# A change to a kernel

A Trainium2 kernel in raw Bass. Each change is traced through the code before it is run; then its result is given, and at the end why.

## The inputs

The reference program's inputs, by name, type and shape:

~~~text
x: float32 [625, 512]
src: int32 [20000]
dst: int32 [20000]
edge_type_3: int32 [20000]
node_type_3: int32 [625]
L0_gnn_W_rel: float32 [3, 512, 512]
L0_gnn_b_rel: float32 [3, 512]
L0_gnn_W_self: float32 [3, 512, 512]
L0_gnn_b_self: float32 [3, 512]
L0_ffn_ln_g: float32 [512]
L0_ffn_ln_b: float32 [512]
L0_ffn_wg_group: float32 [512, 4]
L0_ffn_wg_inner: float32 [4, 512, 8]
L0_ffn_W1: float32 [4, 8, 512, 64]
L0_ffn_b1: float32 [4, 8, 64]
L0_ffn_W2: float32 [4, 8, 64, 512]
L0_ffn_b2: float32 [4, 8, 512]
L0_ffn_gln_g: float32 [4, 512]
L0_ffn_gln_b: float32 [4, 512]
L1_gnn_W1l: float32 [512, 512]
L1_gnn_b1l: float32 [512]
L1_gnn_W1r: float32 [512, 512]
L1_gnn_W2l: float32 [512, 512]
L1_gnn_b2l: float32 [512]
L1_gnn_W2r: float32 [512, 512]
L1_gnn_ln1_w: float32 [512]
L1_gnn_ln1_b: float32 [512]
L1_gnn_ln2_w: float32 [512]
L1_gnn_ln2_b: float32 [512]
L1_ffn_ln_g: float32 [512]
L1_ffn_ln_b: float32 [512]
L1_ffn_w_r: float32 [8, 512]
L1_ffn_b_r: float32 [8]
L1_ffn_W1: float32 [8, 512, 2048]
L1_ffn_b1: float32 [8, 2048]
L1_ffn_W2: float32 [8, 2048, 512]
L1_ffn_b2: float32 [8, 512]
~~~

## The kernel

This version passes the check below. Parts that the changes do not touch are left out, as marked.

~~~python
from contextlib import ExitStack
import numpy as np
import concourse.bass as bass
from concourse import mybir
F32 = mybir.dt.float32
F32R = mybir.dt.float32r
F16 = mybir.dt.float16
I32 = mybir.dt.int32
U32 = mybir.dt.uint32
U16 = mybir.dt.uint16
ALU = mybir.AluOpType
ACT = mybir.ActivationFunctionType
AX = mybir.AxisListType
N = 625
D = 512
NT, TP = 5, 125
NP2 = N + 1
HALF = [(0, 314), (314, 312)]
KD = D // 128
E = 20000
ET = E // TP
UNR = 4
EG = ET // UNR
NR = 3
CW = NR * TP
SUB = [(0, 63), (63, 62)]
NS = NT * len(SUB)
FLAGS = [(0, 3), (3, 6), (6, 9), (9, 10)]
G0, E0 = 4, 8
NX = 8
DH = 2048
SLOTS = 256
NI = 12
assert NI >= (2 * N + NX * (SLOTS - 1)) // SLOTS
EPS = 1e-5
NEG = -3.0e38
HU = 1024
STATIC = 36
PER_ITEM = 16
RING = 4
PARTS = [(0, 3), (3, 5)]
WORK, ACC = {}, {}
# ... lines 43 to 53 left out
LN = {n: i for i, n in enumerate(["x0", "x1", "z", "g0", "g1", "g2", "g3", "x2", "c1", "c2", "x3", "w0"])}
LN_OUT = {n: i for i, n in enumerate([n for n in LN if n[0] != "g"])}
def unit_end(k):
    if k < 3:
        return "work", WORK["Y"] + 5 * (k + 1)
    if k < 6:
        return "work", WORK["SELF"] + 5 * (k - 2)
    if k < 14:
        kind, g = [("h", 0), ("h", 1), ("o", 0), ("h", 2), ("o", 1), ("h", 3), ("o", 2), ("o", 3)][k - 6]
        return ("work", WORK["FF"] + 16 * (g + 1)) if kind == "h" else ("acc", ACC["MOE"] + 5 * (g + 1))
    return [("acc", ACC["C1"] + 5), ("work", WORK["C1"] + 5),
            ("acc", ACC["C2"] + 5), ("work", WORK["C2"] + 5)][k - 14]
def gnn_moe(nc, x_in, ids_in, ntype_in, rows_in, wstat, wmoe, gate_in, b1_0, b2_0, glnb_in,
            rb_in, b1_1, b2_1, out):
    with ExitStack() as ctx:
        def sb(name, shape, dt=F32):
            return ctx.enter_context(nc.sbuf_tensor(name, shape, dt))
        sems = {}
        def sem(name):
            if name not in sems:
                sems[name] = ctx.enter_context(nc.semaphore(name))
            return sems[name]
        X = sb("X", [TP, NT, D])
        U = sb("U", [128, NT, D])
        Z = sb("Z", [128, NT, D])
        HB = sb("HB", [128, NT, D])
        rows = sb("rows", [TP, 6, D])
        raw = sb("raw", [128, RING, HU])
        wsp = sb("wsp", [128, RING, 2, HU], F32R)
        XT = sb("XT", [128, 2, KD, NP2], F32R)
        BIGW = 2 * NR * NT * D + 2 * NT * CW
        BIG = sb("BIG", [128, BIGW], F32R)
# ... lines 86 to 104 left out
        LGT = sb("LGT", [TP, NT, 5, 8])
# ... lines 106 to 113 left out
        rbt = sb("rbt", [TP, NX])
        rdeg = sb("rdeg", [TP, NT])
        cum = sb("cum", [128, 3, NX])
        one8 = sb("one8", [128, 10])
        i12 = sb("i12", [1, NI])
        itf = sb("itf", [1, NI])
        items = sb("items", [1, NI + 1], I32)
        spanf = sb("spanf", [1, 4, NS])
        spans = sb("spans", [1, 3, NS], I32)
        stepno = sb("stepno", [1, EG])
        gsl = sb("gsl", [TP, NT, 4])
        gcur = sb("gcur", [TP, NT, 2])
        sid = sb("sid", [128, 2])
        gs = sb("gs", [128, 2, 2])
        gsum = sb("gsum", [128, 2])
        def flat(t):
            return t[:, :, :].rearrange("p a b -> p (a b)")
        def big(p, off, *shape):
            n = int(np.prod(shape))
            names = list("abcde"[:len(shape)])
            pat = f"p ({' '.join(names)}) -> p {' '.join(names)}"
            return BIG[0:p, off:off + n].rearrange(pat, **dict(zip(names, shape)))
        Y = big(TP, 0, 2, NR * NT, D)
        AC = [big(TP, 2 * NR * NT * D, 2, NT, CW),
              XT[0:TP, :, :, :].rearrange("p a b n -> p (a b n)")[:, 0:2 * NT * CW]
              .rearrange("p (a b n) -> p a b n", a=2, b=NT)]
        HT = big(128, 0, 2, 2, KD, NP2)
        o = 4 * KD * NP2
        IW = big(32, o, 2, NP2)
        o += 2 * NP2
        SEL = big(32, o, 16, 128)
# ... lines 145 to 147 left out
        XS = big(TP, 0, 2, NT, D)
        AT = big(TP, 2 * NT * D, 2, NT, NP2)
        AG = big(128, 2 * NT * D + 2 * NT * NP2, 2, KD, NP2)
        o = 2 * NT * D
        XC = big(128, o, 2, KD, SLOTS)
        o += 2 * KD * SLOTS
        S = big(TP, o, NT, SLOTS)
        o += NT * SLOTS
        HD = big(128, o, 2, 2, 2, SLOTS)
        o += 8 * SLOTS
        ST = big(128, o, 2, N)
        o += 2 * N
        YS = big(128, o, 2, 2, D)
        assert o + 4 * D <= BIGW
        zf, uf, hf = flat(Z), flat(U), flat(HB)
# ... lines 163 to 180 left out
        dg = [hf[0:TP, 500 * i:500 * i + 500].rearrange("p (a n) -> p a n", a=4) for i in range(2)]
        gsb = hf[0:TP, 1040:1080].rearrange("p (a n) -> p a n", a=NT)
        eq1 = hf[0:TP, 1080:1120].rearrange("p (a n) -> p a n", a=NT)
        cbase = hf[0:128, 1120:1128]
        marked = uf[0:1, 0:800].rearrange("p (a c n) -> p a c n", a=2, c=NS)
        present = uf[0:1, 1024:1424].rearrange("p (c n) -> p c n", c=NS)
        ele = hf[0:1, 1400:1400 + NI * NX].rearrange("p (a n) -> p a n", a=NI)
        gsv = hf[0:TP, 1130:1170].rearrange("p (a n) -> p a n", a=NT)
        tri = hf[0:TP, 1200:1263].bitcast(F16)[:, 0:TP]
        sel16 = hf[0:TP, 1270:1290].bitcast(F16).rearrange("p (a n) -> p a n", a=NT)
        stmp, junk = hf[:, 0:N], hf[:, N:2 * N]
        s1 = hf[0:TP, 1250:1250 + NT * SLOTS].rearrange("p (a n) -> p a n", a=NT)
        hid = zf[:, 0:1024].rearrange("p (b c s) -> p b c s", b=2, c=2)
        ysf = zf[:, 1024:2048].rearrange("p (a n) -> p a n", a=2)
        siota = rows[:, 5, 0:SLOTS]
        ps = [ctx.enter_context(nc.psum_tensor(f"bank{i}", [128, 512], F32)) for i in range(8)]
# ... lines 197 to 200 left out
        raw_in = [sem(f"raw_landed{i}") for i in range(RING)]
        weight_hi, weight_lo = sem("weight_hi"), sem("weight_lo")
# ... lines 203 to 218 left out
        sel_ready, diag_ready, items_ready = sem("sel_ready"), sem("diag_ready"), sem("items_ready")
        route_ready, s_ready, st_ready = sem("route_ready"), sem("s_ready"), sem("st_ready")
        xc_full, xc_hi, xc_lo = sem("xc_full"), sem("xc_hi"), sem("xc_lo")
        h_full, hid_done, hd_hi, hd_lo = sem("h_full"), sem("hid_done"), sem("hd_hi"), sem("hd_lo")
        w2_used, o_full, ys_done, ys_hi, ys_lo = (sem("w2_used"), sem("o_full"), sem("ys_done"),
                                                  sem("ys_hi"), sem("ys_lo"))
        sc_full, sc_added = sem("scattered"), sem("scatter_added")
        out_done = sem("out_landed")
        block = ctx.enter_context(nc.Block())
        def bank_w(k):
            return ps[5 + k % 3]
        @block.sync
        def _(sp):
            sp.dma_start(X[:, :, :], x_in).then_inc(x_in_s, 16)
            sp.dma_start(ids, ids_in).then_inc(ids_in_s, 16)
            for n in range(STATIC):
                if n >= RING:
                    sp.wait_ge(weight_lo, n - RING + 1)
                sp.dma_start(raw[:, n % RING, :], wstat[n]).then_inc(raw_in[n % RING], 16)
            sp.wait_ge(items_ready, 1)
            n_items = sp.value_load(items[0:1, NI:NI + 1], min_val=1, max_val=NI)
            with sp.Fori(0, n_items) as i:
                e = sp.value_load(items[0:1, bass.ds(i, 1)], min_val=0, max_val=NX - 1)
                for k in range(PER_ITEM):
                    sp.wait_ge(weight_lo, i * PER_ITEM + (STATIC + k - RING + 1))
                    sp.dma_start(raw[:, k % RING, :],
                                 wmoe[bass.ds(e, 1), k].rearrange("a p n -> (a p) n")
                                 ).then_inc(raw_in[k % RING], 16)
            sp.wait_ge(sc_added, n_items * NT + NT)
            sp.dma_start(out, X[:, :, :]).then_inc(out_done, 16)
            sp.wait_ge(out_done, 16)
        @block.gpsimd
        def _(pool):
            def io(o_, pattern, mul):
                pool.iota(o_, pattern, base=0, channel_multiplier=mul,
                          allow_small_or_imprecise_dtypes=True).then_inc(iotas, 1)
            io(mk[:, :], [[1, 128]], -1)
            io(iota[:, :], [[1, 16]], 0)
            io(mk64[:, :], [[1, 2], [0, 64]], -1)
            io(kg[:, 0, :], [[-8, G0]], 1)
            io(iok, [[1, 1880]], 0)
            io(i12[:, :], [[1, NI]], 0)
            io(sid[:, :], [[128, 2]], 1)
            pool.iota(stepno[:, :], [[1, EG]], base=1, channel_multiplier=0,
                      allow_small_or_imprecise_dtypes=True).then_inc(iotas, 1)
            def lo(slot):
                pool.tensor_tensor(wsp[:, slot, 1, :], raw[:, slot, :],
                                   wsp[:, slot, 0, :].bitcast(F32), ALU.subtract).then_inc(weight_lo, 1)
            for n in range(STATIC):
                pool.wait_ge(weight_hi, n + 1)
                lo(n % RING)
            pool.wait_ge(rows_free, 4)
            io(siota, [[1, SLOTS]], 0)
            pool.wait_ge(items_ready, 1)
            n_items = pool.value_load(items[0:1, NI:NI + 1], min_val=1, max_val=NI)
            with pool.Fori(0, n_items) as i:
                for k in range(PER_ITEM):
                    pool.wait_ge(weight_hi, i * PER_ITEM + (STATIC + k + 1))
                    lo(k % RING)
        @block.scalar
        def _(act):
            def rows_load(dst0, src0, n, sem_):
                for r in range(n):
                    act.dma_start(rows[:, dst0 + r, :],
                                  rows_in[src0 + r:src0 + r + 1, :].partition_broadcast(TP)
                                  .rearrange("p a n -> p (a n)")).then_inc(sem_, 16)
# ... lines 285 to 290 left out
            rows_load(0, 0, 6, rows_in_s[0])
            def copy(dst, src, sem_):
                act.activation(dst, src, ACT.Copy).then_inc(sem_, 1)
            def hi_unit(k):
                if k >= STATIC // 2:
                    return
                for n in (2 * k, 2 * k + 1):
                    act.wait_ge(raw_in[n % RING], 16 * (n // RING + 1))
                    if k >= 2:
                        kind, v = unit_end(k - 2)
                        act.wait_ge(work_full if kind == "work" else acc_full, v)
                    copy(wsp[:, n % RING, 0, :], raw[:, n % RING, :], weight_hi)
            def norm(name):
                act.wait_ge(ln_mom, LN[name] + 1)
                act.activation(std[:, :], mv[:, :, 1], ACT.Sqrt, bias=epst[:, 0:1]).then_inc(ln_std, 1)
            def transposed(name):
                k = WORK[name]
                for dk in range(KD):
                    for a, b in PARTS:
                        act.wait_ge(work_full, k + 1)
                        copy(XT[:, 0, dk, TP * a:TP * b], bank_w(k)[:, 0:TP * (b - a)], xt_hi)
                        k += 1
            def split_rows(s):
                for j in range(NT):
                    act.wait_ge(xs_src, NT * s + j + 1)
                    copy(XS[:, 0, j, :], (U, U, Z)[s][0:TP, j, :], xs_hi)
            def aggregated(name, s):
                k = WORK[name]
                for dk in range(KD):
                    for c0, w in HALF:
                        act.wait_ge(work_full, k + 1)
                        copy(AG[:, 0, dk, c0:c0 + w], bank_w(k)[:, 0:w], ag_hi)
                        k += 1
            def gate_exp(s):
                act.wait_ge(ex_in, s + 1)
                act.activation(ex[:, :, :], ex[:, :, :], ACT.Exp).then_inc(ex_out, 1)
# ... lines 327 to 356 left out
            def hidden(g):
                for s in range(8):
                    cc, (c0, w) = s // 2, HALF[s % 2]
                    k = WORK["FF"] + 16 * g + 2 * s
                    q = 8 * g + s
                    act.wait_ge(work_full, k + 1)
                    if q >= 2:
                        act.wait_ge(f2_done, q - 1)
                    act.activation(f1[q % 2][:, 0:w], bank_w(k)[:, 0:w], ACT.Relu,
                                   bias=b1c[:, 4 * g + cc:4 * g + cc + 1]).then_inc(relu_done, 1)
                    act.wait_ge(f2_done, q + 1)
                    copy(HT[:, g % 2, 0, cc, c0:c0 + w], f2[q % 2][:, 0:w], ht_hi)
# ... lines 369 to 409 left out
            gate_exp(1)
            act.wait_ge(items_ready, 1)
            act.wait_ge(work_drained, WORK["END"])
            def hi_item(i, k):
                act.wait_ge(raw_in[k % RING], i * (16 * PER_ITEM // RING)
                            + 16 * ((STATIC + k) // RING + 1))
                used(i, k - RING)
                copy(wsp[:, k % RING, 0, :], raw[:, k % RING, :], weight_hi)
            def used(i, k):
                kind, q = ORDER[k % PER_ITEM]
                d = k // PER_ITEM
                if kind == "h":
                    act.wait_ge(h_full, i * 16 + (16 * d + 2 * q + 2))
                elif q < 7:
                    act.wait_ge(w2_used, i * 7 + (7 * d + q + 1))
                else:
                    act.wait_ge(o_full, i * 2 + (2 * d + 2))
            for n in range(RING):
                act.wait_ge(raw_in[n], 16 * ((STATIC + n) // RING + 1))
                copy(wsp[:, n, 0, :], raw[:, n, :], weight_hi)
            n_items = act.value_load(items[0:1, NI:NI + 1], min_val=1, max_val=NI)
            with act.Fori(0, n_items) as i:
                e = act.value_load(items[0:1, bass.ds(i, 1)], min_val=0, max_val=NX - 1)
                for dk in range(KD):
                    act.wait_ge(xc_full, i * KD + (dk + 1))
                    copy(XC[:, 0, dk, :], ps[6 + dk % 2][:, 0:SLOTS], xc_hi)
                for m, (kind, q) in enumerate(ORDER):
                    if kind == "h":
                        for f in range(2):
                            n = 2 * q + f
                            act.wait_ge(h_full, i * 16 + (n + 1))
                            if n >= 4:
                                act.wait_ge(hd_lo, i * 16 + (n - 3))
                            act.activation(hid[:, q % 2, f, :], ps[2 + n % 4][:, 0:SLOTS], ACT.Gelu,
                                           bias=b1e[:, bass.ds(e * 16 + n, 1)]).then_inc(hid_done, 1)
                            act.wait_ge(hid_done, i * 16 + (n + 1))
                            copy(HD[:, q % 2, 0, f, :], hid[:, q % 2, f, :], hd_hi)
                    if m >= 1 and m - 1 + RING < PER_ITEM:
                        hi_item(i, m - 1 + RING)
                for h in range(2):
                    act.wait_ge(ys_done, i * 2 + (h + 1))
                    copy(YS[:, 0, h, :], ysf[:, h, :], ys_hi)
                with act.If(i < n_items - 1):
                    for k in range(PER_ITEM, PER_ITEM + RING):
                        hi_item(i, k)
        @block.tensor
        def _(pe):
            w = [0]
            a = [0]
            def work():
                k = w[0]
                if k >= 3:
                    pe.wait_ge(work_drained, k - 2)
                w[0] += 1
                return bank_w(k)
            def acc(j):
                if a[0] >= NT:
                    pe.wait_ge(acc_drained, a[0] - NT + 1)
                a[0] += 1
                return ps[j]
            def three(o_, terms, start, stop):
                last = None
                for n, (lh, ll, rh, rl) in enumerate(terms):
                    for m, (l, r) in enumerate([(lh, rh), (lh, rl), (ll, rh)]):
                        last = pe.matmul(o_, l, r, start=start and n == 0 and m == 0,
                                         stop=stop and n == len(terms) - 1 and m == 2)
                return last
            def weights(k):
                pe.wait_ge(weight_lo, 2 * k + 2)
            def wpart(k, kc, part, c0=0, cw=D):
                return wsp[:, (2 * k) % RING + kc // 2, part, (kc % 2) * D + c0:(kc % 2) * D + c0 + cw]
            def transpose(name, src):
                assert w[0] == WORK[name]
                for dk in range(KD):
                    for t0, t1 in PARTS:
                        b = work()
                        for j in range(t0, t1):
                            last = pe.transpose(b[:, TP * (j - t0):TP * (j - t0 + 1)],
                                                src[0:TP, j, 128 * dk:128 * dk + 128], ident[0:TP, 0:TP])
                        last.then_inc(work_full, 1)
            def rows_by(o_, src, j, k):
                return three(o_, [(src[:, 0, kc, TP * j:TP * j + TP], src[:, 1, kc, TP * j:TP * j + TP],
                                   wpart(k, kc, 0), wpart(k, kc, 1)) for kc in range(KD)], True, True)
            def small(name, c0, n, stride):
                assert w[0] == WORK[name]
                b = work()
                for j in range(NT):
                    for kc in range(KD):
                        for part in range(2):
                            last = pe.matmul(b[0:TP, stride * j:stride * j + n],
                                             XT[:, part, kc, TP * j:TP * j + TP].bitcast(F32),
                                             gw[:, kc, c0:c0 + n], start=kc == 0 and part == 0,
                                             stop=kc == KD - 1 and part == 1)
                last.then_inc(work_full, 1)
            pe.nop().then_inc(oh_used, UNR + ET)
            pe.wait_ge(consts_ready, 1)
            pe.wait_ge(ln_out, NT)
# ... lines 507 to 523 left out
            def messages(c):
                if c == 0:
                    pe.wait_ge(y_lo, NR * NT)
                pe.wait_ge(acc_drained, NT * (c + 1))
                three(work()[0:TP, :],
                      [(AC[c % 2][:, 0, j, TP * r:TP * r + TP], AC[c % 2][:, 1, j, TP * r:TP * r + TP],
                        Y[:, 0, NT * r + j, :], Y[:, 1, NT * r + j, :])
                       for r in range(NR) for j in range(NT)], True, True).then_inc(work_full, 1)
# ... lines 532 to 588 left out
            def second(g, k):
                weights(k)
                pe.wait_ge(ht_lo, 8 * (g + 1))
                for j in range(NT):
                    sl = slice(TP * j, TP * j + TP)
                    b = acc(j)[0:TP, :]
                    three(b, [(HT[:, g % 2, 0, cc, sl], HT[:, g % 2, 1, cc, sl], wpart(k, cc, 0),
                               wpart(k, cc, 1)) for cc in range(KD)], True, False)
                    three(b, [(IW[:, 0, sl], IW[:, 1, sl], B2[:, 0, g, :], B2[:, 1, g, :])],
                          False, True).then_inc(acc_full, 1)
# ... lines 599 to 614 left out
            for i in range(NT):
                terms = [(part, j) for part in range(2) for j in range(NT)]
                for n, (part, j) in enumerate(terms):
                    last = pe.matmul(b[0:TP, i:i + 1], AT[:, part, j, TP * i:TP * i + TP].bitcast(F32),
                                     ones[:, 0:1], start=n == 0, stop=n == len(terms) - 1)
            last.then_inc(work_full, 1)
            def conv(s, k):
                pe.wait_ge(xs_lo, NT * (s + 1))
# ... lines 623 to 649 left out
            for j in range(NT):
                last = pe.matmul(b[:, 64:72], ones_h[:, :], sel16[:, j, :], start=j == 0, stop=j == NT - 1)
            last.then_inc(work_full, 1)
            for t0, t1 in PARTS:
                b = work()
                for j in range(t0, t1):
                    last = pe.transpose(b[0:NX, TP * (j - t0):TP * (j - t0 + 1)], gat[:, j, 0, :],
                                        ident[0:TP, 0:TP])
                last.then_inc(work_full, 1)
            pe.wait_ge(bt_in[1], 16)
            pe.wait_ge(work_drained, WORK["FB"])
# ... lines 661 to 665 left out
                pe.matmul(work()[:, 0:4 * TP], ones[:, :], dg[j % 2].rearrange("p a n -> p (a n)"),
                          start=True, stop=True).then_inc(work_full, 1)
            assert w[0] == WORK["END"] and a[0] == ACC["END"]
            pe.wait_ge(work_drained, WORK["END"])
            pe.wait_ge(acc_drained, ACC["END"])
            n_items = pe.value_load(items[0:1, NI:NI + 1], min_val=1, max_val=NI)
            with pe.Fori(0, n_items) as i:
                pe.wait_ge(s_ready, i + 1)
                for dk in range(KD):
                    if dk < 2:
                        pe.wait_ge(sc_added, i * NT + NT)
                    else:
                        pe.wait_ge(xc_lo, i * KD + (dk - 1))
                    for j in range(NT):
                        for part in range(2):
                            last = pe.matmul(ps[6 + dk % 2][:, 0:SLOTS],
                                             XS[:, part, j, 128 * dk:128 * dk + 128], S[:, j, :],
                                             start=j == 0 and part == 0, stop=j == NT - 1 and part == 1)
                    last.then_inc(xc_full, 1)
                pe.wait_ge(xc_lo, i * KD + KD)
                for m, (kind, q) in enumerate(ORDER):
                    pe.wait_ge(weight_lo, i * PER_ITEM + (STATIC + m + 1))
                    wh = wsp[:, m % RING, 0, :].rearrange("p (a n) -> p a n", a=KD if kind == "h" else 2)
                    wl = wsp[:, m % RING, 1, :].rearrange("p (a n) -> p a n", a=KD if kind == "h" else 2)
                    if kind == "h":
                        for f in range(2):
                            n = 2 * q + f
                            if n >= 4:
                                pe.wait_ge(hid_done, i * 16 + (n - 3))
                            three(ps[2 + n % 4][:, 0:SLOTS],
                                  [(wh[:, kc, 128 * f:128 * f + 128], wl[:, kc, 128 * f:128 * f + 128],
                                    XC[:, 0, kc, :], XC[:, 1, kc, :]) for kc in range(KD)],
                                  True, True).then_inc(h_full, 1)
                    else:
                        pe.wait_ge(hd_lo, i * 16 + (2 * q + 2))
                        for h in range(2):
                            hs = slice(128 * h, 128 * h + 128)
                            last = three(ps[h][:, :],
                                         [(HD[:, q % 2, 0, f, hs], HD[:, q % 2, 1, f, hs],
                                           wh[:, f, :], wl[:, f, :]) for f in range(2)], q == 0, q == 7)
                            if q == 7:
                                last.then_inc(o_full, 1)
                        if q < 7:
                            last.then_inc(w2_used, 1)
                pe.wait_ge(st_ready, i + 1)
                pe.wait_ge(ys_lo, i * 2 + 2)
                for j in range(NT):
                    if j >= 2:
                        pe.wait_ge(sc_added, i * NT + (NT + j - 1))
                    for h in range(2):
                        for part in range(2):
                            last = pe.matmul(ps[6 + j % 2][0:TP, :], ST[:, h, TP * j:TP * j + TP],
                                             YS[:, part, h, :], start=h == 0 and part == 0,
                                             stop=h == 1 and part == 1)
                    last.then_inc(sc_full, 1)
        @block.vector
        def _(dve):
            steps = [0]
            def did(ins):
                ins.then_inc(step, 1)
                steps[0] += 1
            def settle():
                dve.wait_ge(step, steps[0])
            def minus(dst, src, hi, sem_=None):
                ins = dve.tensor_tensor(dst, src, hi.bitcast(F32), ALU.subtract)
                if sem_ is None:
                    did(ins)
                else:
                    ins.then_inc(sem_, 1)
            def moments(name, src):
                for j in range(NT):
                    did(dve.bn_stats(stats[:, j, :], src[0:TP, j, :]))
                settle()
                for j in range(NT):
                    ins = dve.bn_aggr(mv[:, j, :], stats[:, j, :])
                    if j < NT - 1:
                        did(ins)
                ins.then_inc(ln_mom, 1)
                dve.wait_ge(ln_std, LN[name] + 1)
                did(dve.reciprocal(rs[:, :], std[:, :]))
                settle()
            def norm(name, src, dst):
                moments(name, src)
                for j in range(NT):
                    dve.tensor_scalar(dst[0:TP, j, :], src[0:TP, j, :], mv[:, j, 0:1], rs[:, j:j + 1],
                                      ALU.subtract, ALU.mult).then_inc(ln_out, 1)
                dve.wait_ge(ln_out, NT * (LN_OUT[name] + 1))
            xt_n = [0]
            def transposed(name):
                k = WORK[name]
                for dk in range(KD):
                    for t0, t1 in PARTS:
                        xt_n[0] += 1
                        dve.wait_ge(work_full, k + 1)
                        dve.wait_ge(xt_hi, xt_n[0])
                        sl = slice(TP * t0, TP * t1)
                        minus(XT[:, 1, dk, sl], bank_w(k)[:, 0:TP * (t1 - t0)], XT[:, 0, dk, sl],
                              work_drained)
                        k += 1
            def gates(n, s):
# ... lines 766 to 776 left out
                dve.tensor_tensor(ex[:, :, 0:n], v8[:, :, 0:n, 1], v8[:, :, 0:n, 0],
                                  ALU.subtract).then_inc(ex_in, 1)
                settle()
                did(dve.tensor_copy(idxf[:, :, 0:n, :], i8[:, :, 0:n, 0:2]))
# ... lines 781 to 792 left out
                    settle()
                    did(dve.tensor_tensor(o_[:, :, 0:n, :], o_[:, :, 0:n, :],
                                          p12[:, :, 0:n, c:c + 1].to_broadcast(shape), ALU.mult))
                settle()
                did(dve.tensor_tensor(gat[:, :, 0:n, :], gat[:, :, 0:n, :], eqt[:, :, 0:n, :], ALU.add))
                settle()
            dve.nop().then_inc(sc_added, NT)
            dve.nop().then_inc(oh_ready, ET)
            dve.wait_ge(iotas, 8)
            did(dve.tensor_scalar(ident[:, :], mk[:, :], 0.0, None, ALU.is_equal))
            did(dve.memset(ones[:, :], 1.0))
            did(dve.memset(one8[:, :], 1.0))
            did(dve.memset(ones_h[:, :], 1.0))
# ... lines 806 to 817 left out
            settle()
            dve.nop().then_inc(consts_ready, 1)
            dve.wait_ge(x_in_s, 16)
            norm("x0", X, U)
# ... lines 822 to 830 left out
            def y_low(n):
                dve.wait_ge(y_hi, n + 1)
                minus(Y[:, 1, n, :], ytmp[n % 3], Y[:, 0, n, :], y_lo)
# ... lines 834 to 850 left out
            settle()
            dve.nop().then_inc(flags_ready, 1)
            did(dve.scalar_tensor_tensor(ek, etype, float(N), ek, ALU.mult, ALU.add))
            for n, (c0, c1) in enumerate(FLAGS):
# ... lines 855 to 898 left out
            def residual(c):
                k = WORK["AGG"] + c
                dve.wait_ge(work_full, k + 1)
                dve.tensor_tensor(HB[0:TP, c, :], bank_w(k)[0:TP, :], HB[0:TP, c, :],
                                  ALU.add).then_inc(work_drained, 1)
                dve.wait_ge(work_drained, k + 1)
                did(dve.scalar_tensor_tensor(X[:, c, :], HB[0:TP, c, :], 0.0, X[:, c, :],
                                             ALU.max, ALU.add))
# ... lines 907 to 1114 left out
            dve.wait_ge(xs_src, 3 * NT)
            dve.nop().then_inc(z_done, 1)
            dve.nop().then_inc(rows_free, 1)
            for j in range(NT):
                dve.wait_ge(xs_hi, 2 * NT + j + 1)
# ... lines 1120 to 1135 left out
            settle()
            dve.nop().then_inc(sel_ready, 1)
            k = WORK["POS"]
            dve.wait_ge(work_full, k + 1)
# ... lines 1140 to 1148 left out
            did(dve.tensor_tensor(cbase, cum[:, 2, :], cum[:, 1, :], ALU.subtract))
            si = [1, NI, NX]
            did(dve.tensor_tensor(ele[:, :, :], cum[0:1, 2, :].unsqueeze(1).to_broadcast(si),
                                  i12[:, :].unsqueeze(2).to_broadcast(si), ALU.is_le))
            settle()
            did(dve.tensor_reduce(itf[:, :], ele[:, :, :], AX.X, ALU.add))
            settle()
            did(dve.tensor_scalar(itf[:, :], itf[:, :], float(NX - 1), None, ALU.min))
            settle()
            did(dve.tensor_copy(items[:, NI:NI + 1], cum[0:1, 2, NX - 1:NX]))
            settle()
            dve.tensor_copy(items[:, 0:NI], itf[:, :]).then_inc(items_ready, 1)
            did(dve.tensor_scalar(cbase, cbase, float(SLOTS), None, ALU.mult))
            settle()
# ... lines 1163 to 1200 left out
            def s_first(j):
                return dve.tensor_scalar(s1[:, j, :], siota, gcur[:, j, 0:1], None, ALU.is_equal)
            def s_second(j):
                return dve.scalar_tensor_tensor(S[:, j, :], siota, gcur[:, j, 1:2], s1[:, j, :],
                                                ALU.is_equal, ALU.add)
            dve.wait_ge(iotas, 9)
            for j in range(NT):
                did(s_first(j))
            settle()
            for j in range(NT):
                ins = s_second(j)
            ins.then_inc(s_ready, 1)
            dve.wait_ge(items_ready, 1)
            n_items = dve.value_load(items[0:1, NI:NI + 1], min_val=1, max_val=NI)
            with dve.Fori(0, n_items) as i:
                for dk in range(KD):
                    dve.wait_ge(xc_full, i * KD + (dk + 1))
                    dve.wait_ge(xc_hi, i * KD + (dk + 1))
                    minus(XC[:, 1, dk, :], ps[6 + dk % 2][:, 0:SLOTS], XC[:, 0, dk, :], xc_lo)
                def loop_did(ins):
                    ins.then_inc(loop, 1)
                def hidden_low(q):
                    for f in range(2):
                        n = 2 * q + f
                        dve.wait_ge(hd_hi, i * 16 + (n + 1))
                        minus(HD[:, q % 2, 1, f, :], hid[:, q % 2, f, :], HD[:, q % 2, 0, f, :], hd_lo)
                def at(n):
                    dve.wait_ge(loop, i * CHAIN + n)
                hidden_low(0)
                n = 0
                for h in range(2):
                    loop_did(dve.tensor_scalar(stmp, R4[:, 0, :], sid[:, h:h + 1], None, ALU.is_equal))
                    n += 1
                    at(n)
                    loop_did(dve.scalar_tensor_tensor(ST[:, h, :], R4[:, 1, :], sid[:, h:h + 1], stmp,
                                                      ALU.is_equal, ALU.add))
                    n += 1
                    for c in range(2):
                        loop_did(dve.scalar_tensor_tensor(junk, R4[:, c, :], sid[:, h:h + 1],
                                                          R4[:, 2 + c, :], ALU.is_equal, ALU.mult,
                                                          accum_out=gs[:, h, c:c + 1]))
                        n += 1
                        at(n)
                    hidden_low(1 + h)
                dve.tensor_tensor(gsum[:, :], gs[:, :, 0], gs[:, :, 1], ALU.add).then_inc(st_ready, 1)
                loop_did(dve.tensor_scalar(sid[:, :], sid[:, :], float(SLOTS), None, ALU.add))
                n += 1
                hidden_low(3)
                loop_did(dve.tensor_scalar(gcur[:, :, :], gcur[:, :, :], -float(SLOTS), None, ALU.add))
                n += 1
                at(n)
                for j in range(NT):
                    loop_did(s_first(j))
                    n += 1
                hidden_low(4)
                at(n)
                for j in range(NT):
                    ins = s_second(j)
                ins.then_inc(s_ready, 1)
                for q in range(5, 8):
                    hidden_low(q)
                dve.wait_ge(st_ready, i + 1)
                for h in range(2):
                    dve.wait_ge(o_full, i * 2 + (h + 1))
                    dve.tensor_scalar(ysf[:, h, :], ps[h][:, :], gsum[:, h:h + 1], None,
                                      ALU.mult).then_inc(ys_done, 1)
                for h in range(2):
                    dve.wait_ge(ys_hi, i * 2 + (h + 1))
                    minus(YS[:, 1, h, :], ysf[:, h, :], YS[:, 0, h, :], ys_lo)
                for j in range(NT):
                    dve.wait_ge(sc_full, i * NT + (j + 1))
                    dve.tensor_tensor(X[:, j, :], ps[6 + j % 2][0:TP, :], X[:, j, :],
                                      ALU.add).then_inc(sc_added, 1)
                assert n == CHAIN
CHAIN = 15
ORDER = [("h", 0)] + [u for q in range(1, 8) for u in (("h", q), ("o", q - 1))] + [("o", 7)]
def kernel(**inputs):
    import numpy as _np
    import concourse.bacc as _bacc
    from concourse import mybir as _mybir
    from concourse.bass_utils import run_bass_kernel_spmd as _run
    a = {k: _np.asarray(v) for k, v in inputs.items()}
    def unit(m):
        return m.reshape(2, 2, 128, 512).transpose(0, 2, 1, 3).reshape(2, 128, HU)
    def w1_0(g):
        return unit(a["L0_ffn_W1"][g].transpose(1, 0, 2).reshape(D, D))
    def w2_0(g):
        return unit(a["L0_ffn_W2"][g].reshape(D, D))
    units = [unit(a["L0_gnn_W_rel"][r]) for r in range(3)] + [unit(a["L0_gnn_W_self"][t]) for t in range(3)]
    units += [w1_0(0), w1_0(1), w2_0(0), w1_0(2), w2_0(1), w1_0(3), w2_0(2), w2_0(3)]
    units += [unit(a[n].T) for n in ("L1_gnn_W1l", "L1_gnn_W1r", "L1_gnn_W2l", "L1_gnn_W2r")]
    w1 = a["L1_ffn_W1"].reshape(NX, KD, 128, 8, 256).transpose(0, 3, 2, 1, 4).reshape(NX, 8, 128, HU)
    w2 = a["L1_ffn_W2"].reshape(NX, 8, 2, 128, D).transpose(0, 1, 3, 2, 4).reshape(NX, 8, 128, HU)
    wmoe = _np.stack([(w1 if kind == "h" else w2)[:, q] for kind, q in ORDER], 1)
    gate = _np.concatenate([a["L0_ffn_wg_group"], a["L0_ffn_wg_inner"].transpose(1, 0, 2).reshape(D, 32),
                            a["L1_ffn_w_r"].T], 1).reshape(KD, 128, 44).transpose(1, 0, 2)
    rows = [a["L0_gnn_b_rel"], a["L0_gnn_b_self"], a["L0_ffn_ln_g"][None], a["L0_ffn_ln_b"][None],
            a["L0_ffn_gln_g"]]
    rows += [a[n][None] for n in ("L1_gnn_b1l", "L1_gnn_ln1_w", "L1_gnn_ln1_b", "L1_gnn_b2l",
                                  "L1_gnn_ln2_w", "L1_gnn_ln2_b", "L1_ffn_ln_g", "L1_ffn_ln_b")]
    ids = _np.stack([a["src"], a["dst"], a["edge_type_3"]]).reshape(3, ET, TP).transpose(2, 0, 1)
    arrays = {
        "x": a["x"].reshape(NT, TP, D).transpose(1, 0, 2), "ids": ids,
        "ntype": a["node_type_3"].reshape(NT, TP).T, "rows": _np.concatenate(rows),
        "wstat": _np.concatenate(units), "wmoe": wmoe, "gate": gate,
        "b1_0": a["L0_ffn_b1"].reshape(16, 128).T, "b2_0": a["L0_ffn_b2"].reshape(32, D),
        "glnb": a["L0_ffn_gln_b"], "rb": a["L1_ffn_b_r"][None],
        "b1_1": a["L1_ffn_b1"].reshape(NX * 16, 128).T, "b2_1": a["L1_ffn_b2"],
    }
    arrays = {f"in_{k}": _np.ascontiguousarray(v) for k, v in arrays.items()}
    nc = _bacc.Bacc("TRN2", target_bir_lowering=False, num_devices=1)
    args = [nc.dram_tensor(k, v.shape, _mybir.dt.from_np(v.dtype), kind="ExternalInput").ap()
            for k, v in arrays.items()]
    args.append(nc.dram_tensor("out_x", (TP, NT, D), _mybir.dt.float32, kind="ExternalOutput").ap())
    gnn_moe(nc, *args)
    r = _run(nc, [arrays], core_ids=[0])
    return _np.ascontiguousarray(r.results[0]["out_x"].transpose(1, 0, 2).reshape(N, D))
~~~

## The check

Each version is built for the chip and then run in the instruction-level simulator with its race detector on. The run must end, and the outputs must be finite and agree with the reference within bounds. A version can fail by a data race, a semaphore race, a deadlock, NaN or inf, wrong values, a read of memory that it has not written, or a refusal by the build. The simulator fills memory that was never written with NaN and refuses most reads of bytes that still belong to an earlier tile.

## Change 1, to the kernel above

~~~diff
--- before.py
+++ after.py
@@ -117,7 +117,7 @@
         one8 = sb("one8", [128, 10])
         i12 = sb("i12", [1, NI])
         itf = sb("itf", [1, NI])
-        items = sb("items", [1, NI + 1], I32)
+        items = sb("items", [1, 2 * NI + 1], I32)
         spanf = sb("spanf", [1, 4, NS])
         spans = sb("spans", [1, 3, NS], I32)
         stepno = sb("stepno", [1, EG])
@@ -184,7 +184,10 @@
         cbase = hf[0:128, 1120:1128]
         marked = uf[0:1, 0:800].rearrange("p (a c n) -> p a c n", a=2, c=NS)
         present = uf[0:1, 1024:1424].rearrange("p (c n) -> p c n", c=NS)
-        ele = hf[0:1, 1400:1400 + NI * NX].rearrange("p (a n) -> p a n", a=NI)
+        ele, ele2 = [hf[0:1, 1400 + NI * NX * i:1400 + NI * NX * (i + 1)].rearrange("p (a n) -> p a n", a=NI)
+                     for i in range(2)]
+        ends2 = hf[0:1, 1630:1630 + NI]
+        ends, lims = hf[0:1, 1600:1600 + NX], hf[0:1, 1610:1610 + NI]
         gsv = hf[0:TP, 1130:1170].rearrange("p (a n) -> p a n", a=NT)
         tri = hf[0:TP, 1200:1263].bitcast(F16)[:, 0:TP]
         sel16 = hf[0:TP, 1270:1290].bitcast(F16).rearrange("p (a n) -> p a n", a=NT)
@@ -244,6 +247,9 @@
                     sp.dma_start(raw[:, k % RING, :],
                                  wmoe[bass.ds(e, 1), k].rearrange("a p n -> (a p) n")
                                  ).then_inc(raw_in[k % RING], 16)
+            for k in range(RING):
+                sp.wait_ge(weight_lo, n_items * PER_ITEM + (STATIC + k - RING + 1))
+                sp.dma_start(raw[:, k, :], wmoe[0, k]).then_inc(raw_in[k], 16)
             sp.wait_ge(sc_added, n_items * NT + NT)
             sp.dma_start(out, X[:, :, :]).then_inc(out_done, 16)
             sp.wait_ge(out_done, 16)
@@ -424,15 +430,17 @@
                     act.wait_ge(w2_used, i * 7 + (7 * d + q + 1))
                 else:
                     act.wait_ge(o_full, i * 2 + (2 * d + 2))
+            def gathered(done):
+                for dk in range(KD):
+                    act.wait_ge(xc_full, done + (dk + 1))
+                    copy(XC[:, 0, dk, :], ps[6 + dk % 2][:, 0:SLOTS], xc_hi)
+            gathered(0)
             for n in range(RING):
                 act.wait_ge(raw_in[n], 16 * ((STATIC + n) // RING + 1))
                 copy(wsp[:, n, 0, :], raw[:, n, :], weight_hi)
             n_items = act.value_load(items[0:1, NI:NI + 1], min_val=1, max_val=NI)
             with act.Fori(0, n_items) as i:
                 e = act.value_load(items[0:1, bass.ds(i, 1)], min_val=0, max_val=NX - 1)
-                for dk in range(KD):
-                    act.wait_ge(xc_full, i * KD + (dk + 1))
-                    copy(XC[:, 0, dk, :], ps[6 + dk % 2][:, 0:SLOTS], xc_hi)
                 for m, (kind, q) in enumerate(ORDER):
                     if kind == "h":
                         for f in range(2):
@@ -444,14 +452,14 @@
                                            bias=b1e[:, bass.ds(e * 16 + n, 1)]).then_inc(hid_done, 1)
                             act.wait_ge(hid_done, i * 16 + (n + 1))
                             copy(HD[:, q % 2, 0, f, :], hid[:, q % 2, f, :], hd_hi)
-                    if m >= 1 and m - 1 + RING < PER_ITEM:
+                    if (kind, q) == ("h", 7):
+                        gathered(i * KD + KD)
+                    if m >= 1:
                         hi_item(i, m - 1 + RING)
                 for h in range(2):
                     act.wait_ge(ys_done, i * 2 + (h + 1))
                     copy(YS[:, 0, h, :], ysf[:, h, :], ys_hi)
-                with act.If(i < n_items - 1):
-                    for k in range(PER_ITEM, PER_ITEM + RING):
-                        hi_item(i, k)
+                hi_item(i, PER_ITEM + RING - 1)
         @block.tensor
         def _(pe):
             w = [0]
@@ -669,19 +677,32 @@
             pe.wait_ge(work_drained, WORK["END"])
             pe.wait_ge(acc_drained, ACC["END"])
             n_items = pe.value_load(items[0:1, NI:NI + 1], min_val=1, max_val=NI)
-            with pe.Fori(0, n_items) as i:
-                pe.wait_ge(s_ready, i + 1)
+            def gather(i):
+                pe.wait_ge(s_ready, i + 2)
                 for dk in range(KD):
-                    if dk < 2:
+                    if dk >= 2:
+                        pe.wait_ge(xc_lo, i * KD + (KD + dk - 1))
+                    elif not isinstance(i, int):
                         pe.wait_ge(sc_added, i * NT + NT)
-                    else:
-                        pe.wait_ge(xc_lo, i * KD + (dk - 1))
                     for j in range(NT):
                         for part in range(2):
                             last = pe.matmul(ps[6 + dk % 2][:, 0:SLOTS],
                                              XS[:, part, j, 128 * dk:128 * dk + 128], S[:, j, :],
                                              start=j == 0 and part == 0, stop=j == NT - 1 and part == 1)
                     last.then_inc(xc_full, 1)
+            def scatter(i):
+                pe.wait_ge(st_ready, i + 1)
+                pe.wait_ge(ys_lo, i * 2 + 2)
+                for j in range(NT):
+                    if j >= 2:
+                        pe.wait_ge(sc_added, i * NT + (j - 1))
+                    for h in range(2):
+                        for part in range(2):
+                            last = pe.matmul(ps[6 + j % 2][0:TP, :], ST[:, h, TP * j:TP * j + TP],
+                                             YS[:, part, h, :], start=h == 0 and part == 0,
+                                             stop=h == 1 and part == 1)
+                    last.then_inc(sc_full, 1)
+            def item(i, tiles):
                 pe.wait_ge(xc_lo, i * KD + KD)
                 for m, (kind, q) in enumerate(ORDER):
                     pe.wait_ge(weight_lo, i * PER_ITEM + (STATIC + m + 1))
@@ -696,28 +717,29 @@
                                   [(wh[:, kc, 128 * f:128 * f + 128], wl[:, kc, 128 * f:128 * f + 128],
                                     XC[:, 0, kc, :], XC[:, 1, kc, :]) for kc in range(KD)],
                                   True, True).then_inc(h_full, 1)
+                        if q == 1:
+                            scatter(i)
+                        if q == 7:
+                            gather(i)
                     else:
                         pe.wait_ge(hd_lo, i * 16 + (2 * q + 2))
-                        for h in range(2):
+                        for h in range(tiles):
                             hs = slice(128 * h, 128 * h + 128)
                             last = three(ps[h][:, :],
                                          [(HD[:, q % 2, 0, f, hs], HD[:, q % 2, 1, f, hs],
                                            wh[:, f, :], wl[:, f, :]) for f in range(2)], q == 0, q == 7)
                             if q == 7:
-                                last.then_inc(o_full, 1)
+                                last.then_inc(o_full, 2 // tiles)
                         if q < 7:
                             last.then_inc(w2_used, 1)
-                pe.wait_ge(st_ready, i + 1)
-                pe.wait_ge(ys_lo, i * 2 + 2)
-                for j in range(NT):
-                    if j >= 2:
-                        pe.wait_ge(sc_added, i * NT + (NT + j - 1))
-                    for h in range(2):
-                        for part in range(2):
-                            last = pe.matmul(ps[6 + j % 2][0:TP, :], ST[:, h, TP * j:TP * j + TP],
-                                             YS[:, part, h, :], start=h == 0 and part == 0,
-                                             stop=h == 1 and part == 1)
-                    last.then_inc(sc_full, 1)
+            gather(-1)
+            with pe.Fori(0, n_items) as i:
+                wide = pe.value_load(items[0:1, bass.ds(i + (NI + 1), 1)], min_val=0, max_val=1)
+                with pe.If(wide > 0):
+                    item(i, 2)
+                with pe.Else():
+                    item(i, 1)
+            scatter(n_items)
         @block.vector
         def _(dve):
             steps = [0]
@@ -796,7 +818,6 @@
                 settle()
                 did(dve.tensor_tensor(gat[:, :, 0:n, :], gat[:, :, 0:n, :], eqt[:, :, 0:n, :], ALU.add))
                 settle()
-            dve.nop().then_inc(sc_added, NT)
             dve.nop().then_inc(oh_ready, ET)
             dve.wait_ge(iotas, 8)
             did(dve.tensor_scalar(ident[:, :], mk[:, :], 0.0, None, ALU.is_equal))
@@ -1152,6 +1173,21 @@
                                   i12[:, :].unsqueeze(2).to_broadcast(si), ALU.is_le))
             settle()
             did(dve.tensor_reduce(itf[:, :], ele[:, :, :], AX.X, ALU.add))
+            did(dve.scalar_tensor_tensor(ends, cbase[0:1, :], float(SLOTS), b[0:1, 64:72],
+                                         ALU.mult, ALU.add))
+            did(dve.tensor_scalar(lims, i12[:, :], float(SLOTS), 128.5, ALU.mult, ALU.add))
+            did(dve.tensor_tensor(ele2, cbase[0:1, :].unsqueeze(1).to_broadcast(si),
+                                  i12[:, :].unsqueeze(2).to_broadcast(si), ALU.is_le))
+            settle()
+            did(dve.tensor_tensor(ele2, ele2, ele, ALU.subtract))
+            settle()
+            did(dve.tensor_tensor(ele2, ele2, ends.unsqueeze(1).to_broadcast(si), ALU.mult))
+            settle()
+            did(dve.tensor_reduce(ends2, ele2, AX.X, ALU.add))
+            settle()
+            did(dve.tensor_tensor(ends2, ends2, lims, ALU.is_gt))
+            settle()
+            did(dve.tensor_copy(items[:, NI + 1:], ends2))
             settle()
             did(dve.tensor_scalar(itf[:, :], itf[:, :], float(NX - 1), None, ALU.min))
             settle()
@@ -1210,13 +1246,23 @@
             for j in range(NT):
                 ins = s_second(j)
             ins.then_inc(s_ready, 1)
-            dve.wait_ge(items_ready, 1)
+            did(dve.memset(ST.bitcast(F32), 0.0))
+            dve.memset(YS.bitcast(F32), 0.0).then_inc(ys_lo, 2)
+            settle()
+            dve.nop().then_inc(st_ready, 1)
+            def gathered(done):
+                for dk in range(KD):
+                    dve.wait_ge(xc_full, done + (dk + 1))
+                    dve.wait_ge(xc_hi, done + (dk + 1))
+                    minus(XC[:, 1, dk, :], ps[6 + dk % 2][:, 0:SLOTS], XC[:, 0, dk, :], xc_lo)
+            def scattered(i):
+                for j in range(NT):
+                    dve.wait_ge(sc_full, i * NT + (j + 1))
+                    dve.tensor_tensor(X[:, j, :], ps[6 + j % 2][0:TP, :], X[:, j, :],
+                                      ALU.add).then_inc(sc_added, 1)
+            gathered(0)
             n_items = dve.value_load(items[0:1, NI:NI + 1], min_val=1, max_val=NI)
             with dve.Fori(0, n_items) as i:
-                for dk in range(KD):
-                    dve.wait_ge(xc_full, i * KD + (dk + 1))
-                    dve.wait_ge(xc_hi, i * KD + (dk + 1))
-                    minus(XC[:, 1, dk, :], ps[6 + dk % 2][:, 0:SLOTS], XC[:, 0, dk, :], xc_lo)
                 def loop_did(ins):
                     ins.then_inc(loop, 1)
                 def hidden_low(q):
@@ -1227,6 +1273,9 @@
                 def at(n):
                     dve.wait_ge(loop, i * CHAIN + n)
                 hidden_low(0)
+                hidden_low(1)
+                scattered(i)
+                hidden_low(2)
                 n = 0
                 for h in range(2):
                     loop_did(dve.tensor_scalar(stmp, R4[:, 0, :], sid[:, h:h + 1], None, ALU.is_equal))
@@ -1241,25 +1290,25 @@
                                                           accum_out=gs[:, h, c:c + 1]))
                         n += 1
                         at(n)
-                    hidden_low(1 + h)
+                    hidden_low(3 + h)
                 dve.tensor_tensor(gsum[:, :], gs[:, :, 0], gs[:, :, 1], ALU.add).then_inc(st_ready, 1)
                 loop_did(dve.tensor_scalar(sid[:, :], sid[:, :], float(SLOTS), None, ALU.add))
                 n += 1
-                hidden_low(3)
                 loop_did(dve.tensor_scalar(gcur[:, :, :], gcur[:, :, :], -float(SLOTS), None, ALU.add))
                 n += 1
                 at(n)
                 for j in range(NT):
                     loop_did(s_first(j))
                     n += 1
-                hidden_low(4)
+                hidden_low(5)
                 at(n)
                 for j in range(NT):
                     ins = s_second(j)
                 ins.then_inc(s_ready, 1)
-                for q in range(5, 8):
-                    hidden_low(q)
-                dve.wait_ge(st_ready, i + 1)
+                hidden_low(6)
+                hidden_low(7)
+                gathered(i * KD + KD)
+                dve.wait_ge(st_ready, i + 2)
                 for h in range(2):
                     dve.wait_ge(o_full, i * 2 + (h + 1))
                     dve.tensor_scalar(ysf[:, h, :], ps[h][:, :], gsum[:, h:h + 1], None,
@@ -1267,11 +1316,8 @@
                 for h in range(2):
                     dve.wait_ge(ys_hi, i * 2 + (h + 1))
                     minus(YS[:, 1, h, :], ysf[:, h, :], YS[:, 0, h, :], ys_lo)
-                for j in range(NT):
-                    dve.wait_ge(sc_full, i * NT + (j + 1))
-                    dve.tensor_tensor(X[:, j, :], ps[6 + j % 2][0:TP, :], X[:, j, :],
-                                      ALU.add).then_inc(sc_added, 1)
                 assert n == CHAIN
+            scattered(n_items)
 CHAIN = 15
 ORDER = [("h", 0)] + [u for q in range(1, 8) for u in (("h", q), ("o", q - 1))] + [("o", 7)]
 def kernel(**inputs):
~~~

### Trace

1. Hunks in order.
 - `items` grows to 2*NI+1 = 25 int32.
 - New `hf` views: `ele2`, `ends`, `lims`, `ends2`.
 - sp issues four more `raw` loads after its loop.
 - act: XC copies move to `gathered`, before the loop and after h7. `hi_item` runs for k = 4..19 without the `If`.
 - PE: `gather(-1)` before the loop. `scatter(i)` after h1, `gather(i)` after h7, `scatter(n_items)` last. `item(i, tiles)` sits in If/Else, and `o_full` rises by `2 // tiles`.
 - DVE: the `sc_added` preload goes. Wide flags are computed. ST and YS are zeroed, with `ys_lo` +2 and `st_ready` +1. `gathered`/`scattered` and the `hidden_low` calls move.

2. `hf` views: `ele` 1400..1496, `ele2` 1496..1592, `ends` 1600..1608, `lims` 1610..1622, `ends2` 1630..1642. They are disjoint, and below 2560. `s1` (1250..2530) covers them but is written later on DVE. `sel16` ends at 1290. Lines 163-180 are left out and may hold other views.

3. Flag arithmetic. `cbase` is the first item of an expert and `cum[:,2]` its end. `ele2 - ele` is one exactly where item i belongs to e. `ends` = 256*start + count, compared with 256*i + 128.5. With start 2 and count 300: item 2 gives 812 > 640.5, wide; item 3 gives 812 > 896.5 false, with 44 slots left, narrow. Correct. `cbase` is settled before `ends` reads it, and is scaled later. Each dependent step has a `settle`. `items[:, NI+1:]` is written on DVE before the `items_ready` increment. PE's highest index is 11+13 = 24, inside 25.

4. `b[0:1, 64:72]` is the count row of the POS bank, one PSUM input with an SBUF one, which is legal. Whether POS is drained earlier is in left-out lines 1140-1148. PE waits `work_drained >= WORK["FB"]` before the diagonal matmuls, which needs later drains as well. Nothing printed shows a conflict.

5. Weight ring. act copies four units, then k = 4..18 for m = 1..15, then 19: 16 per trip. For the last trip k = 16..19 it waits `raw_in` at 64(n-1) + 16*14 = 16(4n+10). Each slot receives 9 static + 4n + 1 extra loads, the same number. sp's extra waits end at `weight_lo` 16n+36, exactly the pool total. `hi_item(i,16)` needs o5 (`w2_used` 7i+6), before h7 on PE. k = 18 needs o6, k = 19 needs o7 (`o_full` 2i+2). Unit 19's raw load needs unit 15's low part, which precedes o7. No cycle.

6. XC. Does `gathered` overwrite XC under h7? `gather(i)` follows h7 on PE, matmuls complete in order as the Trainium skill's TensorE page states, and act waits `xc_full`. Counts: prologue 1..4, trip i gives 4i+5..4i+8; `item(i)` waits `xc_lo` 4i+4. For i = -1 the dk = 2 wait is 1, dk = 3 is 2. Closed.

7. S. DVE rewrites S in trip i after the previous `gathered` saw all four `xc_full`. `s_ready` is 1 before the loop, so `gather(i)` waits i+2, raised in trip i before DVE's own `gathered`. Closed.

8. Banks 6 and 7. `scatter(i)` j = 0,1 follows `xc_lo` 4i+4; j = 2 waits `sc_added` 5i+1, j = 4 waits 5i+3. `gather(i)` waits 5i+5, all scattered tiles. `scatter(n_items)` has no `xc_lo` wait, but waits `ys_lo` 2n+2, incremented by DVE after its `gathered` minus on that FIFO queue; that minus itself waited for act through `xc_hi`. sp's wait 5n+5 equals n+1 scatters. Closed.

9. Banks 0 and 1. o0 of item i follows `scatter(i)`, which waits `ys_lo` 2i+2, so the earlier DVE reads of both banks are over. Banks 2..5 for n < 4: the previous o7 waited `hd_lo` 16i+16, implying the Gelu reads. Closed.

10. ST and YS. Trip i rewrites ST after `scattered(i)` saw `sc_full`. YS is rewritten after `ys_done`, later still. Scatter 0 waits `st_ready` 1 and `ys_lo` 2, both from the zeroing, so it adds zero to X. The region at 5376..8674 past offset 5120 lies over AT and AG, whose PE readers precede the POS work DVE has consumed. Both views are fully zeroed, including rows 125..127 of YS. The memsets write through an F32 view and the matmul reads F32R; zero needs no rounding.

11. DVE order for deadlock. `scattered(i)` needs only h0, h1 and scatter on PE. `hidden_low(2)` then allows act to go on at n = 8; act n = 4 waits `hd_lo` 1, n = 6 waits 3. `hidden_low(7)` precedes `gathered`, while act copies after its h7. `CHAIN`: 8 + 2 + 5 = 15. HD[q%2] is rewritten after h_q, which follows o_{q-2}. Across items act first waits `ys_done`. No cycle.

12. Narrow item: PE leaves ps[1] alone, yet DVE computes `ysf[:, 1, :]` = ps[1] * `gsum[:, 1:2]`. Is ps[1] finite? For slots 128..255 beyond the count `gsum` is 0, so stale finite values vanish. After any wide item all 128 rows are written. If the very first item is narrow, ps[1] holds what `acc(1)[0:TP, :]` left in rows 0..124; rows 125..127 have no printed writer, and 0 * NaN is NaN. This depends on the count of the first nonempty expert: the average is 1250/8 = 156, above 128, so the first item is more likely wide. Left-out PE phases may also have written full rows. The fault is possible, not certain.

13. `pe.If(wide > 0)` / `pe.Else()`: each branch issues the same semaphore totals; `o_full` gets 2 either way. Whether the builder takes this form cannot be settled from the printed lines, though `act.If` is in the passing code.

14. Weighing: the semaphore arithmetic closes for first, middle and last trips. The riskiest new access is the DVE read of ps[1] after a narrow item; it closes through `gsum` zero once a wide item has written the bank, which the mean count favours for the first item. The remaining risk is NaN from rows 125..127. A pass is the forecast.

Verdict before the run: it passes the check (chance of passing: 69 in 100).

### Result

The version read memory that it had not written, or went out of bounds.

~~~text
RuntimeError: Attempt to read data for psum tensor bank1 (id: 2) accessed memory that's partially uninitialized
~~~

## Trying a fix

Step 12 found it: `bank1` in the message is `ps[1]`, which a narrow first item leaves to its old writers, likely only `[0:TP, :]`, while `ysf[:, 1, :]` reads 128 rows. A repair must give all rows finite values before the loop.

~~~diff
--- before.py
+++ after.py
@@ -1247,4 +1247,6 @@
                 ins = s_second(j)
             ins.then_inc(s_ready, 1)
+            dve.wait_ge(acc_drained, ACC["END"])
+            did(dve.memset(ps[1][:, :], 0.0))
             did(dve.memset(ST.bitcast(F32), 0.0))
             dve.memset(YS.bitcast(F32), 0.0).then_inc(ys_lo, 2)
~~~

All 128 rows of `ps[1]` become zero after the last accumulator is drained. `settle` and `st_ready` order the memset before `scatter(0)`, hence before the first `o0`, so no matmul races it. A narrow item multiplies finite data by zero. The new wait repeats one that PE passes before `gather(-1)`. What remains is a second fault that the early stop hid, such as a race on the POS bank or on later trips. Chance of passing: 83 in 100.

The patched version passed the check.

The run confirms that a zeroed `ps[1]` answers the refusal and shows no second fault behind it; it was not run on a chip. The patch cures the fault: a narrow item now scales finite data. No run shows that the added `acc_drained` wait is needed. It adds one write of the bank and keeps the narrow branch. A repair did not have to write the bank before the loop: the h = 1 read could be skipped for narrow items instead, if `YS[:, :, 1, :]` stays finite and the counts of `ys_done`, `ys_hi` and `ys_lo` stay as they are. The earlier writers' height remains a guess at left-out lines.

## Why change 1 failed

The deciding rule is the checker's: a read of PSUM needs written bytes, whatever factor the value then meets. `2 // tiles` releases both of DVE's reads although a narrow item writes one bank. Before the change, `for h in range(2)` had PE write both banks over all 128 rows in every item before DVE read them.

On a chip the harm is conditional (not run). The PSUM page says a fresh process reads 0.0 but contents persist across kernels. A leftover NaN or inf would survive the zero factor and reach X through the `YS` matmul; a finite leftover would vanish.

The trace in hindsight. Step 12 found the place: rows 125..127 of `ps[1]` "have no printed writer" if the first item is narrow. It called the fault possible but played it down with "the average is 1250/8 = 156", so the first item is "more likely wide". An average over eight experts does not bound one expert's count, and `ends2` is set per item from those counts; a count of 128 or less for the first nonempty expert is enough. Step 12 also looked for NaN as the failure, whereas the check refuses the read itself. Step 14 then used the mean again to close the access and forecast a pass. The `for h in range(tiles)` write beside the unconditional read of `ps[h][:, :]` showed before the run that, in the printed lines, only routing data protected rows 125..127 of the read. The ring counts of step 5 and the semaphore counts of steps 6 to 9 hold on a recount.

To carry over. When a change makes a write conditional but leaves the read unconditional, check that every byte read was written before the first read on the path that skips the write; neither a zero factor nor an average count closes it.
